# Rework of the quantise-and-store tail: fewer passes per piece, new staging places and load order for x, output stores split over two queues

A Trainium2 kernel in raw Bass, reviewed for correctness before it was run.

## The reference

~~~python
import numpy as np
import jax
import jax.numpy as jnp
def _softmax(x, axis=-1):
    return jax.nn.softmax(x, axis=axis)
def _gelu(x):
    return jax.nn.gelu(x, approximate=True)
def _silu(x):
    return jax.nn.silu(x)
def _sigmoid(x):
    return jax.nn.sigmoid(x)
def _layernorm(x, axis=-1, eps=1e-05):
    m = jnp.mean(x, axis=axis, keepdims=True)
    v = jnp.var(x, axis=axis, keepdims=True)
    return (x - m) / jnp.sqrt(v + eps)
def _scatter_add(tgt, idx, src, axis=0):
    return tgt.at[idx].add(src)
def _segment_sum(src, seg, n):
    return jax.ops.segment_sum(src, seg, n)
kernel_name = 'mk_adaln_ffn_d1_seqx_r4_644fcb'
def setup_inputs(seed: int=0):
    np.random.seed(seed)
    _w = jnp.asarray
    def _rec_inputs():
        import jax
        import jax.numpy as jnp
        _rk = jax.random.key(seed)
        x = -7.109e-05 + 0.9999 * jax.random.normal(jax.random.fold_in(_rk, 1), (128, 64, 512), jnp.float32)
        _lenS = 64 - jax.random.randint(jax.random.fold_in(_rk, 7), (128,), 0, max(1, 64 // 4) + 1, jnp.int32)
        _lenS2 = 64 - jax.random.randint(jax.random.fold_in(_rk, 8), (128,), 0, max(1, 64 // 4) + 1, jnp.int32)
        itok_B_1_198 = jax.random.randint(jax.random.fold_in(_rk, 11), (128,), 1, 199, jnp.int32)
        return (x, itok_B_1_198)
    x, itok_B_1_198 = _rec_inputs()
    def _L0_cond_setup():
        import jax, jax.numpy as jnp
        import numpy as np
        B, C, T = (128, 64, 512)
        S, D = (200, 64)
        key = jax.random.key(seed)
        k1, k2, k3 = jax.random.split(key, 3)
        x = jax.random.normal(k1, (B, C, T), dtype=jnp.float32)
        conditions = jax.random.randint(k2, (B,), 0, S, dtype=jnp.int64)
        weights = jax.random.normal(k3, (S, C, D), dtype=jnp.float32) / jnp.sqrt(jnp.float32(C))
        return {'x': x, 'conditions': conditions, 'weights': weights}
    _L0_cond_all = _L0_cond_setup()
    _L0_cond_in = {k: v for k, v in _L0_cond_all.items() if k in ('weights',)}
    del _L0_cond_all
    def _L0_ffn_setup():
        import jax, jax.numpy as jnp
        import numpy as np
        THRESHOLD = 0.05
        ACT_BITS = 4
        QMAX = 2 ** (ACT_BITS - 1) - 1
        EPS = 1e-08
        def ternarize(W, threshold):
            absW = jnp.abs(W)
            delta = threshold * jnp.max(absW)
            mask = absW > delta
            n = jnp.maximum(jnp.sum(mask), 1)
            alpha = jnp.sum(jnp.where(mask, absW, 0.0)) / n
            Wt = alpha * jnp.sign(W) * mask
            return W + jax.lax.stop_gradient(Wt - W)
        def ternary_linear(x, W, b, threshold=THRESHOLD):
            Wq = ternarize(W, threshold)
            return jnp.einsum('bsd,hd->bsh', x, Wq) + b
        def fp4_activation(x):
            scale = jnp.max(jnp.abs(x)) / QMAX + EPS
            q = jnp.clip(jnp.round(x / scale), -QMAX, QMAX) * scale
            return x + jax.lax.stop_gradient(q - x)
        key = jax.random.key(seed)
        k1, k2, k3, k4, k5 = jax.random.split(key, 5)
        B, S, D, H = (2, 1024, 512, 2048)
        x = jax.random.normal(k1, (B, S, D), dtype=jnp.float32)
        W1 = jax.random.normal(k2, (H, D), dtype=jnp.float32) * (1.0 / np.sqrt(D))
        b1 = jax.random.normal(k3, (H,), dtype=jnp.float32) * 0.02
        W2 = jax.random.normal(k4, (D, H), dtype=jnp.float32) * (1.0 / np.sqrt(H))
        b2 = jax.random.normal(k5, (D,), dtype=jnp.float32) * 0.02
        return {'x': x, 'W1': W1, 'b1': b1, 'W2': W2, 'b2': b2}
    _L0_ffn_all = _L0_ffn_setup()
    _L0_ffn_in = {k: v for k, v in _L0_ffn_all.items() if k in ('W1', 'b1', 'W2', 'b2')}
    del _L0_ffn_all
    return {'x': x, 'itok_B_1_198': itok_B_1_198, 'L0_cond_weights': _L0_cond_in['weights'], 'L0_ffn_W1': _L0_ffn_in['W1'], 'L0_ffn_b1': _L0_ffn_in['b1'], 'L0_ffn_W2': _L0_ffn_in['W2'], 'L0_ffn_b2': _L0_ffn_in['b2']}
def reference(x, itok_B_1_198, L0_cond_weights, L0_ffn_W1, L0_ffn_b1, L0_ffn_W2, L0_ffn_b2):
    import jax
    import jax.numpy as jnp
    def _L0_cond_ref(x, conditions, weights):
        import jax, jax.numpy as jnp
        import numpy as np
        B, C, T = (128, 64, 512)
        S, D = (200, 64)
        w = weights[conditions]
        return jnp.einsum('bct,bcd->bdt', x, w)
    def _L0_ffn_ref(x, W1, b1, W2, b2):
        import jax, jax.numpy as jnp
        import numpy as np
        THRESHOLD = 0.05
        ACT_BITS = 4
        QMAX = 2 ** (ACT_BITS - 1) - 1
        EPS = 1e-08
        def ternarize(W, threshold):
            absW = jnp.abs(W)
            delta = threshold * jnp.max(absW)
            mask = absW > delta
            n = jnp.maximum(jnp.sum(mask), 1)
            alpha = jnp.sum(jnp.where(mask, absW, 0.0)) / n
            Wt = alpha * jnp.sign(W) * mask
            return W + jax.lax.stop_gradient(Wt - W)
        def ternary_linear(x, W, b, threshold=THRESHOLD):
            Wq = ternarize(W, threshold)
            return jnp.einsum('bsd,hd->bsh', x, Wq) + b
        def fp4_activation(x):
            scale = jnp.max(jnp.abs(x)) / QMAX + EPS
            q = jnp.clip(jnp.round(x / scale), -QMAX, QMAX) * scale
            return x + jax.lax.stop_gradient(q - x)
        h = ternary_linear(x, W1, b1)
        h = jax.nn.gelu(h, approximate=False)
        y = ternary_linear(h, W2, b2)
        return fp4_activation(y)
    x = x + _L0_ffn_ref(_L0_cond_ref(x, itok_B_1_198, L0_cond_weights), L0_ffn_W1, L0_ffn_b1, L0_ffn_W2, L0_ffn_b2)
    return x
_drawn_inputs = setup_inputs
def setup_inputs(seed=0):
    import zlib
    import numpy as np
    out = dict(_drawn_inputs(seed))
    spreads = {}
    factors = {}
    for name, (base, spread) in spreads.items():
        noise = np.random.default_rng([zlib.crc32(name.encode()), seed]).standard_normal(out[name].shape)
        drawn = base * np.exp(spread * noise) if base else spread * noise
        out[name] = jnp.asarray(drawn.astype(out[name].dtype))
    for name, factor in factors.items():
        out[name] = (out[name] * factor).astype(out[name].dtype)
    return out
~~~

## The kernel before

This version passed the check below.

Parts that the change does not touch are left out, as marked.

~~~python
import concourse.bass as bass
from concourse import mybir
from concourse.alu_op_type import AluOpType as ALU
from contextlib import ExitStack
FP32 = mybir.dt.float32
FP16 = mybir.dt.float16
I32 = mybir.dt.int32
ACT = mybir.ActivationFunctionType
AX = mybir.AxisListType
RMAX = bass.bass_isa.ReduceOp.max
RADD = bass.bass_isa.ReduceOp.add
P = 128
def build(nc, x, cond, wcond, W1, b1, W2, b2, out):
    B, C, T = x.shape
    S = wcond.shape[0]
    H = W1.shape[0]
    ROWS = B * C
    R = 512
    NB = ROWS // R
    RT = R // P
    KT = T // P
    HT = H // P
    WCH = 4
    HC = HT // WCH
    LOADS = 8
    HL = HT // LOADS
    THRESHOLD, QMAX, EPS = 0.05, 7.0, 1e-8
    TOP = float(2 ** 14)
    TINY = float(2.0 ** -100)
    EXPONENT = 0x7F800000
    MAGIC = 1.5 * 2 ** 23
    HB = 4
    BB = R // C
    HALF = BB // 2
    AHEAD = 6
    TURNS2 = {10: (0, 1), 11: (2, 3), 12: (4, 5), 13: (6, 7), 14: (8, 9), 15: (10, 11)}
    TURNED = sum(len(t) for t in TURNS2.values())
    DIRECT = 2
    x_v = x.rearrange("b c t -> (b c) t").rearrange("(n p) t -> p n t", p=P)
    x_cbt = x.rearrange("b c t -> c b t")
    out_v = out.rearrange("b c t -> (b c) t").rearrange("(n p) t -> p n t", p=P)
# ... lines 42 to 45 left out
    with ctx:
        def sb(name, shape, dt):
            return ctx.enter_context(nc.sbuf_tensor(name, shape, dt))
        def pb(name, shape, dt):
            return ctx.enter_context(nc.psum_tensor(name, shape, dt))
        def sem(name):
            return ctx.enter_context(nc.semaphore(name))
        NY = NB - 2
        y = sb("y", [P, NY, RT, T], FP32)
        yx = sb("yx", [P, RT, T], FP32)
        yc = sb("yc", [P, RT, T], FP32)
        wts = sb("wts", [P, 2 * KT * H + 2 * HT * R], FP16)
        T1T = wts[:, 0:KT * H].rearrange("p (k h) -> p k h", k=KT)
        T2T = wts[:, KT * H:2 * KT * H].rearrange("p (j n) -> p j n", j=HT)
        hsp = wts[:, 2 * KT * H:].rearrange("p (a j r) -> p a j r", a=2, j=HT)
        g = sb("g", [P, HB, R], FP32)
        xs = sb("xs", [P, BB, T], FP16)
        b2b = sb("b2b", [P, T], FP32)
        wg = sb("wg", [P, BB, C], FP32)
        ws = sb("ws", [P, 2, BB, C], FP16)
        condb = sb("condb", [P, B], I32)
        idx = sb("idx", [P, B], I32)
        ids = sb("ids", [P, BB], I32)
        ident = sb("ident", [P, P], FP16)
        ident2 = sb("ident2", [P, P], FP16)
        nident = sb("nident", [P, P], FP16)
        idf = sb("idf", [HT, HT], FP32)
        ones = sb("ones", [P, P], FP16)
        b1r = sb("b1r", [HT, P], FP32)
        b1t = sb("b1t", [P, HT], FP32)
        st = sb("st", [P, 128], FP32)
        ymax = sb("ymax", [P, NB * RT], FP32)
        HALVED = (0, 1, 2)
        PIECES = [(b, slice(m, m + 1)) for b in HALVED for m in (0, 1)] + [(b, slice(0, 2)) for b in range(len(HALVED), NB)]
        BY_VECTOR = [1, 3, 5, 6] + list(range(8, len(PIECES), 3))
        def y_of(b):
            return y[:, b, :, :] if b < NY else (yx[:, :, :], psEnd[1])[b - NY]
        def y_piece(b, m):
            return (y_of(b) if b < NY else psEnd[b - NY]).rearrange("p (m n) t -> p m n t", m=2)[:, m, :, :]
        def x_piece(b, m):
            return xtail[b % XS][:, m, :, :]
        def q_piece(n):
            m = PIECES[n][1]
            space = [wg[:, :, :].rearrange("p b d -> p (b d)").bitcast(FP16),
                     ws[:, :, :, :].rearrange("p a b d -> p (a b d)")][n] if n < 2 else \
                y_piece(*PIECES[n - 2]).bitcast(FP16).rearrange("p m n t -> p (m n t)")
            return space[:, 0:(m.stop - m.start) * 2 * T].rearrange("p (m n t) -> p m n t", n=2, t=T)
        xd = yx[:, :, :]
        csp = yc[:, :, :].bitcast(FP16).rearrange("p r t -> p (r t)")\
            .rearrange("p (a k r) -> p a k r", a=2, k=KT)
        def f16(ap):
            return ap.bitcast(FP16).rearrange("p s r t -> p (s r t)")
        w1abs = y[:, 0:4, :, :].rearrange("p s r t -> p (s r) t")
        w1s = y[:, 4:8, :, :].rearrange("p s r t -> p (s r) t")
        w2s = y[:, 8:12, :, :].rearrange("p s r t -> p (s r t)").rearrange("p (n h) -> p n h", n=RT)
        pos1 = f16(y[:, 12:14, :, :]).rearrange("p (j t) -> p j t", j=HT)
        mask1 = hsp[:, 0, :, :]
        tern2 = f16(y[:, 0:2, :, :]).rearrange("p (n h) -> p n h", n=RT)
        neg2 = f16(y[:, 2:4, :, :]).rearrange("p (n h) -> p n h", n=RT)
        dump_v = y[:, 12, :, :].rearrange("p r t -> p (r t)")
        xdirect = [hsp[:, 1, 0:HT // 2, :].rearrange("p j r -> p (j r)").bitcast(FP32).rearrange("p (r t) -> p r t", r=RT),
                   y[:, 4, :, :]]
        wdirect = ws[:, :, :, :].rearrange("p a b d -> p (a b d)").bitcast(FP32)\
            .rearrange("p (r n) -> p r n", r=RT)
        cf = g[:, :, :]
        def place(ap):
            return ap.rearrange("p (m n t) -> p m n t", m=2, n=2)
        t1_rows = T1T.rearrange("p k h -> p (k h)").bitcast(FP32).rearrange("p (m n w t) -> p w m n t", m=2, n=2, t=T)
        rest = wts[:, KT * H:].bitcast(FP32)
        parts = rest.rearrange("p (w m n t) -> p w m n t", w=3, m=4, n=2)
        xtail = [place(xs[:, :, :].rearrange("p b t -> p (b t)").bitcast(FP32)),
                 t1_rows[:, 0, :, :, :], t1_rows[:, 1, :, :, :],
                 place(yc[:, :, :].rearrange("p r t -> p (r t)")),
                 place(yx[:, :, :].rearrange("p r t -> p (r t)")),
                 place(g[:, :, :].rearrange("p j r -> p (j r)"))]
        xtail += [parts[:, w, 0:2, :, :] for w in range(3)]
        xtail += [parts[:, 0:2, 2, :, :], parts[:, 0:2, 3, :, :], parts[:, 2, 2:4, :, :]]
        XS = len(xtail)
        APART = (9, 10)
        idt = xs[:, 0, 0:2 * B].bitcast(I32)
        slots = iter(range(128))
        def stat(n=1):
            s = [next(slots) for _ in range(n)]
            return st[:, s[0]:s[0] + n]
        wm1, wm2 = stat(LOADS), stat(RT)
        mx1, mx1r = stat(2), stat(2)
        mx2, mx2r = stat(), stat()
        dl1, nd1, dl2, nd2 = stat(), stat(), stat(), stat()
        rs1, rs1s, rs1r = stat(WCH), stat(), stat()
        n1, n1c, sm1, alpha1, alpha1p = stat(), stat(), stat(), stat(), stat()
        aw2, at2 = stat(RT), stat(RT)
        sum2, sum2r = stat(2), stat(2)
        xw, xwr, bxw, pxw, rxw, sxw = (stat(2) for _ in range(6))
        cinv = stat(2)
        n2c, alpha2 = stat(), stat()
        pm, ms, mr = stat(KT), stat(2), stat(2)
        bc, pc, rc, s_c = stat(), stat(), stat(), stat()
        bh, bh2, ph, rh, s_h = stat(), stat(), stat(), stat(), stat()
        ascale, yscale = stat(), stat()
        ym, ymr, qs, qi = stat(), stat(), stat(), stat()
        magp, magn, zero, first_gelu = stat(), stat(), stat(), stat()
        ps = pb("ps", [P, HB + 4, T], FP32)
        psH = ps[:, 0:HB, :]
        psC = ps[:, HB:HB + 2, :].rearrange("p i (k r) -> p (i k) r", k=KT // 2)
        psY = ps[:, HB + 2:, :]
        psC0 = psH[:, 0:2, :].rearrange("p i (k r) -> p (i k) r", k=KT // 2)
        psN = ps[:, HB, :]
        psEnd = [ps[:, 0:HB, :], ps[:, HB:, :]]
        cond_loaded, b1_loaded, b2_loaded = sem("cond_loaded"), sem("b1_loaded"), sem("b2_loaded")
        w1_loaded = [sem(f"w1_loaded{c}") for c in range(LOADS)]
        w2_loaded = [sem(f"w2_loaded{c}") for c in range(RT)]
        w_gathered = [sem("w_gathered0"), sem("w_gathered1")]
        pool_waited = sem("pool_waited")
# ... lines 159 to 174 left out
        xw_part, xw_all, xscale_ready = sem("xw_part"), sem("xw_all"), sem("xscale_ready")
        xhi_made, x_split = sem("xhi_made"), sem("x_split")
        c_made, c_copied = sem("c_made"), sem("c_copied")
        cmax_part, cmax_all = sem("cmax_part"), sem("cmax_all")
        cscale_ready, hscale_ready = sem("cscale_ready"), sem("hscale_ready")
        chi_made, c_split = sem("chi_made"), sem("c_split")
        h_summed, g_made, hhi_made, h_split = sem("h_summed"), sem("g_made"), sem("hhi_made"), sem("h_split")
        quarters_used = sem("quarters_used")
        y_moved = sem("y_moved")
        y_summed, y_stored, y_maxed = sem("y_summed"), sem("y_stored"), sem("y_maxed")
        dve_step = sem("dve_step")
        ymax_part, ymax_all, q_ready = sem("ymax_part"), sem("ymax_all"), sem("q_ready")
        xt_loaded = [sem(f"xt_loaded{s}") for s in range(XS)]
        q_rounded_vector = sem("q_rounded_vector")
        place_stored = [sem(f"place_stored{b}") for b in range(NB - XS)]
        q_rounded, q_clipped, q_whole, o_made = sem("q_rounded"), sem("q_clipped"), sem("q_whole"), sem("o_made")
        o_stored = sem("o_stored")
        block = ctx.enter_context(nc.Block())
        @block.sync
        def _(sp):
            def load_direct(b):
                sp.dma_start(xdirect[b], x_v[:, b * RT:(b + 1) * RT, :]).then_inc(xdirect_loaded, 16)
            def load_half(n, first_batch):
                for a in range(2):
                    sp.dma_start(xd[a * C:(a + 1) * C, :, :], x_cbt[:, bass.ds(first_batch, HALF), :])\
                        .then_inc(xd_loaded, 16)
            sp.dma_start(condb[:, :], cond.rearrange("(a b) -> a b", a=1).to_broadcast([P, B])).then_inc(cond_loaded, 16)
            for c in range(LOADS):
                sp.dma_start(w1s[:, c * HL:(c + 1) * HL, :], W1_v[:, c * HL:(c + 1) * HL, :]).then_inc(w1_loaded[c], 16)
            load_direct(0)
            sp.wait_ge(w_gathered[1], 16 * HALF)
            for n in range(RT):
                sp.dma_start(w2s[:, n, :], W2_v[:, n, :]).then_inc(w2_loaded[n], 16)
            load_half(0, DIRECT * BB)
            sp.wait_ge(t1_made, WCH)
            sp.wait_ge(w1abs_made, LOADS)
            load_direct(1)
            with sp.Fori(1, 2 * (NB - DIRECT)) as n:
                sp.wait_ge(x_split, n)
                load_half(n, n * HALF + DIRECT * BB)
            def transfers(b, m):
                cut = [slice(i, i + 1) for i in range(m.start, m.stop)] if b % XS in APART else [m]
                return [(slice(b * RT + 2 * c.start, b * RT + 2 * c.stop), x_piece(b, c)) for c in cut]
            def load_tail(b):
                for rows, to in transfers(b, slice(0, 2)):
                    sp.dma_start(to, x_v[:, rows, :].rearrange("p (m n) t -> p m n t", n=2)).then_inc(xt_loaded[b % XS], 16)
            sp.wait_ge(c_made, 2 * NB)
            load_tail(0)
            sp.wait_ge(h_summed, NB * HT - HT // 2)
            load_tail(1)
            sp.wait_ge(h_summed, NB * HT)
            for b in range(2, 4):
                load_tail(b)
            sp.wait_ge(y_moved, 1)
            sp.wait_ge(y_maxed, (NB - 1) * RT)
            load_tail(4)
            sp.wait_ge(h_split, NB * HT)
            load_tail(5)
            sp.wait_ge(quarters_used, 2)
            for b in range(6, 9):
                load_tail(b)
            sp.wait_ge(quarters_used, 3)
            load_tail(9)
            sp.wait_ge(y_summed, NB * RT)
            for b in range(10, XS):
                load_tail(b)
            for n, (b, m) in enumerate(PIECES):
                sp.wait_ge(o_made, n + 1)
                stored = place_stored[b] if b + XS < NB else o_stored
                for rows, source in transfers(b, m):
                    sp.dma_start(out_v[:, rows, :].rearrange("p (m n) t -> p m n t", n=2), source).then_inc(stored, 16)
                if b >= 1 and m.stop == 2 and b - 1 + XS < NB:
                    sp.wait_ge(place_stored[b - 1], 32 if b - 1 in HALVED else 16)
                    load_tail(b - 1 + XS)
            sp.wait_ge(o_stored, 16 * (XS + len(APART)))
            for b in range(NB - XS):
                sp.wait_ge(place_stored[b], 32 if b in HALVED else 16)
        @block.gpsimd
        def _(pool):
            steps = [0]
            def link(ins):
                steps[0] += 1
                ins.then_inc(pool_step, 1)
                pool.wait_ge(pool_step, steps[0])
            nc.gpsimd.iota(idx[0:C, :], [[0, B]], base=0, channel_multiplier=1)
            link(nc.gpsimd.iota(idx[C:P, :], [[0, B]], base=0, channel_multiplier=1))
            pool.wait_ge(cond_loaded, 16)
            link(nc.gpsimd.tensor_scalar(idt, condb[:, :], 0.0, float(S), ALU.is_lt, ALU.mult))
            link(nc.gpsimd.tensor_tensor(idt, idt, condb[:, :], ALU.add))
            link(nc.gpsimd.tensor_scalar(idt, idt, 0.0, float(S - 1), ALU.max, ALU.min))
            link(nc.gpsimd.tensor_scalar(idt, idt, float(C), None, ALU.mult))
            link(nc.gpsimd.tensor_tensor(idx[:, :], idx[:, :], idt, ALU.add))
            def gather(b, columns, direct=False):
                nc.gpsimd.tensor_copy(ids[:, :], columns).then_inc(ids_made, 1)
                pool.wait_ge(ids_made, b + 1)
                pool.sem_inc(pool_waited, 1)
                for j in range(BB):
                    side = slice(j % 2 * C, (j % 2 + 1) * C)
                    nc.gpsimd.indirect_dma_start(
                        out=wdirect[side, j // 2, side] if direct else wg[:, j, :], out_offset=None, in_=w_rows[:, :],
                        in_offset=bass.IndirectOffsetOnAxis(ap=ids[0:C if direct else P, j:j + 1],
                                                            axis=0)).then_inc(w_gathered[j // HALF], 16)
            pool.wait_ge(diagonal_cleared, 1)
# ... lines 278 to 315 left out
        def _(pe):
# ... lines 317 to 406 left out
            def block_step(i, first_block):
                if not first_block:
                    condition(i + 1, 0)
                second(i, 0, wait_bank=not first_block)
                condition(i + 1, 1, direct=first_block)
                second(i, 1, wait_bank=not first_block)
                for r in range(2, RT):
                    second(i, r)
# ... lines 415 to 419 left out
            def last_second(r, j, last):
# ... lines 421 to 423 left out
                return ins
            pe.wait_ge(y_stored, RT * (NB - 1))
            pe.wait_ge(c_copied, 2 * NB)
            for j in range(3 * HT // 4):
                pe.wait_ge(h_split, HT * (NB - 1) + j + 1)
                for r in range(RT):
                    ins = last_second(r, j, False)
                if j % (HT // 4) == HT // 4 - 1:
                    ins.then_inc(quarters_used, 1)
            for r in range(RT):
                for j in range(3 * HT // 4, HT):
                    if r == 0:
                        pe.wait_ge(h_split, HT * (NB - 1) + j + 1)
                    ins = last_second(r, j, j == HT - 1)
                ins.then_inc(y_summed, 1)
        @block.scalar
        def _(act):
            act.dma_start(b1r[:, :], b1.rearrange("(j p) -> j p", p=P)).then_inc(b1_loaded, 16)
            act.dma_start(b2b[:, :], b2.rearrange("(a n) -> a n", a=1).to_broadcast([P, T])).then_inc(b2_loaded, 16)
            def copy_c(b, half, direct=False):
                act.wait_ge(c_made, 2 * b + half + 1)
                rows = slice(half * HALF * C, (half + 1) * HALF * C)
                bank = psC0 if direct and b == 0 and half == 1 else psC[:, :, :]
                nc.scalar.activation(cf[:, :, rows], bank, ACT.Copy,
                                     scale=1.0 if direct else cinv[:, half:half + 1]).then_inc(c_copied, 1)
            def high_x(n, half):
                act.wait_ge(xscale_ready, n + 1)
                js = slice(half * HALF, (half + 1) * HALF)
                nc.scalar.activation(xs[:, js, :], xd, ACT.Copy, scale=sxw[:, 0:1])
                nc.scalar.activation(ws[:, 0, js, :], wg[:, js, :], ACT.Copy, scale=sxw[:, 1:2]).then_inc(xhi_made, 1)
            def high_c(b):
                act.wait_ge(cscale_ready, b + 1)
                act.wait_ge(c_copied, 2 * b + 2)
                for k in (slice(0, KT // 2), slice(KT // 2, KT)):
                    nc.scalar.activation(csp[:, 0, k, :], cf[:, k, :], ACT.Copy, scale=s_c).then_inc(chi_made, 1)
            def gelu(b, j, wait_slot=True):
                act.wait_ge(h_summed, HT * b + j + 1)
                if wait_slot:
                    act.wait_ge(h_split, HT * b + j - HB + 1)
                nc.scalar.activation(g[:, j % HB, :], psH[:, j % HB, :], ACT.Gelu, bias=b1t[:, j:j + 1],
                                     scale=ascale).then_inc(g_made, 1)
            def high_h(b, j):
                act.wait_ge(g_made, HT * b + j + 1)
                nc.scalar.activation(hsp[:, 0, j, :], g[:, j % HB, :], ACT.Copy, scale=s_h).then_inc(hhi_made, 1)
            def hidden(b, beside):
                act.wait_ge(hscale_ready, b + 1)
                act.wait_ge(c_split, 2 * b + 2)
                for j in range(HT):
                    gelu(b, j, wait_slot=j >= HB)
# ... lines 473 to 476 left out
            def store1(j):
                act.wait_ge(w_turned, j + 1)
                nc.scalar.activation(T1T[:, :, j * P:(j + 1) * P],
                                     psY[:, j % 2, :].rearrange("p (k h) -> p k h", k=KT), ACT.Copy).then_inc(w_stored, 1)
            def store2(j):
                act.wait_ge(w_turned, HT + j + 1)
                nc.scalar.activation(T2T[:, j, :], psY[:, j % 2, :], ACT.Copy).then_inc(w_stored, 1)
            act.wait_ge(zero_made, 1)
            nc.scalar.activation(first_gelu, zero, ACT.Gelu)
            for c in range(LOADS):
                act.wait_ge(w1_loaded[c], 16)
                nc.scalar.activation(w1abs[:, c * HL:(c + 1) * HL, :], w1s[:, c * HL:(c + 1) * HL, :], ACT.Abs)\
                    .then_inc(w1abs_made, 1)
            act.wait_ge(delta1_ready, 1)
            act.wait_ge(w1abs_made, LOADS)
            def relu1(c):
                dump = T2T[:, c * HC:(c + 1) * HC, :]
# ... lines 494 to 504 left out
            for j in range(HC, AHEAD + 1):
                store1(j)
            act.wait_ge(relu_summed, WCH)
            def stores(j):
                if AHEAD + 1 + j < HT:
                    store1(AHEAD + 1 + j)
                for n in TURNS2.get(j, ()):
                    store2(n)
            hidden(0, stores)
            for j in range(TURNED, HT):
                store2(j)
            act.wait_ge(h_split, HT)
            copy_c(1, 0, direct=True)
            act.wait_ge(t2_made, WCH)
            for n in range(RT):
                nc.scalar.activation(neg2[:, n, :], tern2[:, n, :], ACT.Abs, accum_out=at2[:, n:n + 1])\
                    .then_inc(w2_counted, 1)
            def block_step(i, first_block=False, last=False):
                if not first_block:
                    act.wait_ge(h_split, HT * i + HT)
                    copy_c(i + 1, 0)
                copy_c(i + 1, 1, direct=first_block)
                high_c(i + 1)
                if not last:
                    high_x(2 * i, 0)
                hidden(i + 1, lambda j: high_x(2 * i + 1, 1) if j == 5 and not last else None)
            block_step(0, first_block=True)
            with act.Fori(1, NB - 2) as i:
                block_step(i)
            block_step(NB - 2, last=True)
            act.wait_ge(y_stored, RT * (NB - 1))
            nc.scalar.activation(psEnd[0], yx[:, :, :], ACT.Copy).then_inc(y_moved, 1)
            act.wait_ge(q_ready, 1)
            act.wait_ge(y_moved, 1)
            def rounded(n):
                piece_y = y_piece(*PIECES[n])
                nc.scalar.activation(piece_y, piece_y, ACT.Identity, scale=qi, bias=magp).then_inc(q_rounded, 1)
            def whole(n):
                if n in BY_VECTOR:
                    act.wait_ge(q_rounded_vector, BY_VECTOR.index(n) + 1)
                else:
                    act.wait_ge(q_rounded, n + 1 - sum(v < n for v in BY_VECTOR))
                if n >= 2:
                    act.wait_ge(o_made, n - 1)
                nc.scalar.activation(q_piece(n), y_piece(*PIECES[n]), ACT.Identity, bias=magn).then_inc(q_whole, 1)
            rounded(0)
            for n in range(1, len(PIECES)):
                if n not in BY_VECTOR:
                    rounded(n)
                whole(n - 1)
            whole(len(PIECES) - 1)
        @block.vector
        def _(dve):
            steps = [0]
            def link(ins):
                steps[0] += 1
                ins.then_inc(dve_step, 1)
                dve.wait_ge(dve_step, steps[0])
            def bits(ap):
                return ap.bitcast(I32)
            def max_c(b, lk):
                dve.wait_ge(c_copied, 2 * b + 2)
                lk(nc.vector.tensor_reduce(pm, cf, AX.X, ALU.max, apply_absolute_value=True))
                nc.vector.tensor_reduce(ms[:, 0:1], pm, AX.X, ALU.max)
                nc.vector.tensor_reduce(ms[:, 1:2], pm, AX.X, ALU.add).then_inc(cmax_part, 1)
            def scale_c(b, lk):
                dve.wait_ge(cmax_all, b + 1)
                lk(nc.vector.tensor_scalar(bc, mr[:, 0:1], TINY, None, ALU.max))
                lk(nc.vector.tensor_scalar(bits(pc), bits(bc), EXPONENT, None, ALU.bitwise_and))
                lk(nc.vector.reciprocal(rc, pc))
                nc.vector.tensor_scalar(s_c, rc, TOP, None, ALU.mult).then_inc(cscale_ready, 1)
            def scale_h(b, lk):
                lk(nc.vector.tensor_scalar(bh, mr[:, 1:2], alpha1p, mx1r[:, 1:2], ALU.mult, ALU.add))
                lk(nc.vector.tensor_scalar(bh2, bh, TINY, None, ALU.max))
                lk(nc.vector.tensor_scalar(bits(ph), bits(bh2), EXPONENT, None, ALU.bitwise_and))
                lk(nc.vector.reciprocal(rh, ph))
                nc.vector.tensor_scalar(s_h, rh, TOP, None, ALU.mult)
                nc.vector.tensor_scalar(ascale, pc, 1.0 / TOP, alpha1, ALU.mult, ALU.mult).then_inc(hscale_ready, 1)
            def low_c(b):
                dve.wait_ge(cscale_ready, b + 1)
                for h in range(2):
                    dve.wait_ge(chi_made, 2 * b + h + 1)
                    k = slice(h * KT // 2, (h + 1) * KT // 2)
                    nc.vector.scalar_tensor_tensor(out=csp[:, 1, k, :].rearrange("p k r -> p (k r)"),
                                                   in0=cf[:, k, :].rearrange("p k r -> p (k r)"), scalar=s_c,
                                                   in1=csp[:, 0, k, :].rearrange("p k r -> p (k r)"),
                                                   op0=ALU.mult, op1=ALU.subtract).then_inc(c_split, 1)
            def low_h(b, j):
                dve.wait_ge(hhi_made, HT * b + j + 1)
                nc.vector.scalar_tensor_tensor(out=hsp[:, 1, j, :], in0=g[:, j % HB, :], scalar=s_h,
                                               in1=hsp[:, 0, j, :], op0=ALU.mult, op1=ALU.subtract).then_inc(h_split, 1)
            def store_y(b, r, tile_y, bank=None):
                dve.wait_ge(y_summed, RT * b + r + 1)
                nc.vector.scalar_tensor_tensor(out=tile_y, in0=psY[:, r % 2, :] if bank is None else bank, scalar=yscale, in1=b2b[:, :],
                                               op0=ALU.mult, op1=ALU.add).then_inc(y_stored, 1)
            def max_y(b, r, tile_y, slot, wait_last=True):
                dve.wait_ge(y_stored, RT * b + r + 1)
                if wait_last:
                    dve.wait_ge(y_maxed, RT * b + r)
                nc.vector.tensor_reduce(slot, tile_y, AX.X, ALU.max, apply_absolute_value=True).then_inc(y_maxed, 1)
            def ternary2(c):
                hc = slice(c * HC * P, (c + 1) * HC * P)
# ... lines 607 to 609 left out
            def max_xw(n, half, b):
                dve.wait_ge(xd_loaded, 32 * n + 32)
                dve.wait_ge(w_gathered[half], 16 * HALF * b + 16 * HALF)
                js = slice(half * HALF, (half + 1) * HALF)
                nc.vector.tensor_reduce(xw[:, 0:1], xd, AX.XY, ALU.max, apply_absolute_value=True)
                nc.vector.tensor_reduce(xw[:, 1:2], wg[:, js, :], AX.XY, ALU.max, apply_absolute_value=True)\
                    .then_inc(xw_part, 1)
            def scale_xw(n, half, lk):
                dve.wait_ge(xw_all, n + 1)
                lk(nc.vector.tensor_scalar(bxw, xwr, TINY, None, ALU.max))
                lk(nc.vector.tensor_scalar(bits(pxw), bits(bxw), EXPONENT, None, ALU.bitwise_and))
                lk(nc.vector.reciprocal(rxw, pxw))
                nc.vector.tensor_scalar(sxw, rxw, TOP, None, ALU.mult).then_inc(xscale_ready, 1)
                lk(nc.vector.tensor_scalar(cinv[:, half:half + 1], pxw[:, 0:1], 1.0 / TOP, None, ALU.mult))
                lk(nc.vector.tensor_scalar(cinv[:, half:half + 1], cinv[:, half:half + 1], 1.0 / TOP, pxw[:, 1:2],
                                           ALU.mult, ALU.mult))
            def low_x(n, half):
                dve.wait_ge(xhi_made, n + 1)
                dve.wait_ge(xscale_ready, n + 1)
                js = slice(half * HALF, (half + 1) * HALF)
                def flat(ap):
                    return ap.rearrange("p b t -> p (b t)")
                low = flat(xs[C:P, js, :])
                nc.vector.scalar_tensor_tensor(out=low, in0=flat(xd[C:P, :, :]), scalar=sxw[C:P, 0:1], in1=low,
                                               op0=ALU.mult, op1=ALU.subtract)
                nc.vector.scalar_tensor_tensor(out=flat(ws[:, 1, js, :]), in0=flat(wg[:, js, :]), scalar=sxw[:, 1:2],
                                               in1=flat(ws[:, 0, js, :]), op0=ALU.mult, op1=ALU.subtract)\
                    .then_inc(x_split, 1)
            nc.vector.memset(wdirect, 0.0).then_inc(diagonal_cleared, 1)
            nc.vector.memset(magp, MAGIC)
            nc.vector.memset(zero, 0.0).then_inc(zero_made, 1)
            nc.vector.memset(magn, -MAGIC)
            for c in range(LOADS):
                dve.wait_ge(w1_loaded[c], 16)
                last = nc.vector.tensor_reduce(wm1[:, c:c + 1], w1s[:, c * HL:(c + 1) * HL, :], AX.XY, ALU.max,
                                               apply_absolute_value=True)
            link(last)
            dve.wait_ge(b1_turned, 1)
            nc.vector.tensor_copy(b1t[:, :], psY[:, 0, 0:HT]).then_inc(b1_ready, 1)
            dve.wait_ge(b1_ready, 1)
            nc.vector.tensor_reduce(mx1[:, 1:2], b1t[:, :], AX.X, ALU.max, apply_absolute_value=True)
            nc.vector.tensor_reduce(mx1[:, 0:1], wm1, AX.X, ALU.max).then_inc(max1_part, 1)
            dve.wait_ge(max1_all, 1)
            nc.vector.tensor_scalar(dl1, mx1r[:, 0:1], THRESHOLD, None, ALU.mult)
            link(nc.vector.tensor_scalar(nd1, mx1r[:, 0:1], -THRESHOLD, None, ALU.mult))
            dve.sem_inc(delta1_ready, 1)
            def flat1(w, c):
                return w[:, c * HC:(c + 1) * HC, :].rearrange("p j t -> p (j t)")
            def mask_w1(c):
                nc.vector.tensor_scalar(flat1(mask1, c), flat1(w1abs, c), dl1, None, ALU.is_gt)
# ... lines 660 to 674 left out
            dve.wait_ge(relu_summed, WCH)
            nc.vector.tensor_reduce(rs1s, rs1, AX.X, ALU.add).then_inc(sum1_part, 1)
            dve.wait_ge(n1_counted, 1)
            nc.vector.tensor_reduce(n1, psN, AX.X, ALU.add).then_inc(n_read, 1)
            dve.wait_ge(n_read, 1)
            link(nc.vector.tensor_scalar(n1c, n1, 1.0, None, ALU.max))
# ... lines 681 to 691 left out
            link(last)
            nc.vector.tensor_reduce(mx2, wm2, AX.X, ALU.max).then_inc(max2_part, 1)
            low_h(0, 2)
            dve.wait_ge(max2_all, 1)
# ... lines 696 to 707 left out
            dve.wait_ge(w2_counted, RT)
            nc.vector.tensor_reduce(sum2[:, 1:2], at2, AX.X, ALU.add).then_inc(sum2_part, 1)
            dve.wait_ge(sum2_all, 1)
            link(nc.vector.tensor_scalar(n2c, sum2r[:, 1:2], 1.0, None, ALU.max))
# ... lines 712 to 715 left out
            def block_step(i, tile_y, slot, lk, first_block, last_block=False):
                store_y(i, 0, tile_y(0))
                max_y(i, 0, tile_y(0), slot(0), wait_last=not first_block)
                max_c(i + 1, lk)
                scale_c(i + 1, lk)
# ... lines 721 to 744 left out
            def tiles_of(b):
                return lambda r: y_of(b)[:, r, :], lambda r: ymax[:, RT * b + r:RT * b + r + 1]
            block_step(0, *tiles_of(0), link, True)
            STEPS = 19
            start = steps[0] - STEPS
            with dve.Fori(1, NY) as i:
                done = [0]
                def lk(ins):
# ... lines 753 to 757 left out
                assert done[0] == STEPS, done
            steps[0] += STEPS * (NY - 1)
            block_step(NB - 2, *tiles_of(NB - 2), link, False, last_block=True)
            tile_y, slot = tiles_of(NB - 1)
            for r in range(RT):
                store_y(NB - 1, r, tile_y(r), tile_y(r))
                max_y(NB - 1, r, tile_y(r), slot(r))
            dve.wait_ge(y_maxed, RT * NB)
            nc.vector.tensor_reduce(ym, ymax[:, :], AX.X, ALU.max).then_inc(ymax_part, 1)
            dve.wait_ge(ymax_all, 1)
            link(nc.vector.tensor_scalar(qs, ymr, 1.0 / QMAX, EPS, ALU.mult, ALU.add))
            nc.vector.reciprocal(qi, qs).then_inc(q_ready, 1)
            def rounded(n):
                piece_y = y_piece(*PIECES[n])
                nc.vector.tensor_scalar(piece_y, piece_y, qi, MAGIC, ALU.mult, ALU.add).then_inc(q_rounded_vector, 1)
            def clipped(n):
                dve.wait_ge(q_whole, n + 1)
                nc.vector.tensor_scalar(q_piece(n), q_piece(n), QMAX, -QMAX, ALU.min, ALU.max).then_inc(q_clipped, 1)
            def added(n):
                b, m = PIECES[n]
                dve.wait_ge(q_clipped, n + 1)
                dve.wait_ge(xt_loaded[b % XS], (32 if b % XS in APART else 16) * (b // XS + 1))
                nc.vector.scalar_tensor_tensor(out=x_piece(b, m), in0=q_piece(n), scalar=qs, in1=x_piece(b, m),
                                               op0=ALU.mult, op1=ALU.add).then_inc(o_made, 1)
            dve.wait_ge(q_ready, 1)
            for n in range(len(PIECES)):
                if n + 1 in BY_VECTOR:
                    rounded(n + 1)
                clipped(n)
                added(n)
_INS = ['x', 'itok_B_1_198', 'L0_cond_weights', 'L0_ffn_W1', 'L0_ffn_b1', 'L0_ffn_W2', 'L0_ffn_b2']
def kernel(**inputs):
    import numpy as _np
    import concourse.bacc as _bacc
    from concourse import mybir as _mybir
    from concourse.bass_utils import run_bass_kernel_spmd as _run
    nc = _bacc.Bacc("TRN2", target_bir_lowering=False, num_devices=1,
                    dynamic_dma_scratch_size=4096)
    arrays, args = {}, []
    for name in _INS:
        a = _np.ascontiguousarray(inputs[name])
        arrays[f"in_{name}"] = a
        args.append(nc.dram_tensor(f"in_{name}", a.shape, _mybir.dt.from_np(a.dtype), kind="ExternalInput").ap())
    out = nc.dram_tensor("out_0", arrays["in_x"].shape, FP32, kind="ExternalOutput").ap()
    build(nc, *args, out)
    r = _run(nc, [arrays], core_ids=[0])
    return r.results[0]["out_0"]
~~~

## The change

The tail rounds y by adding 1.5·2^23 and then reads the rounded integer straight from the low 16 bits of the fp32 word as int16, so the passes that subtracted the constant and clipped are dropped. Each of the sixteen blocks gets its own place for x. The last four reuse y blocks 0 to 3 once those are consumed, so no load waits for a store. Staging places are cut so that freed quarters of the weight area can be filled sooner. The first block is cut finer, and every second later store is issued from the scalar queue.

~~~diff
--- before.py
+++ after.py
@@ -4,8 +4,9 @@
 from contextlib import ExitStack
 FP32 = mybir.dt.float32
 FP16 = mybir.dt.float16
 I32 = mybir.dt.int32
+I16 = mybir.dt.int16
 ACT = mybir.ActivationFunctionType
 AX = mybir.AxisListType
 RMAX = bass.bass_isa.ReduceOp.max
 RADD = bass.bass_isa.ReduceOp.add
@@ -74,23 +75,29 @@
         b1r = sb("b1r", [HT, P], FP32)
         b1t = sb("b1t", [P, HT], FP32)
         st = sb("st", [P, 128], FP32)
         ymax = sb("ymax", [P, NB * RT], FP32)
-        HALVED = (0, 1, 2)
-        PIECES = [(b, slice(m, m + 1)) for b in HALVED for m in (0, 1)] + [(b, slice(0, 2)) for b in range(len(HALVED), NB)]
-        BY_VECTOR = [1, 3, 5, 6] + list(range(8, len(PIECES), 3))
+        ALL = slice(0, 2)
+        CUT = {0: [(slice(m, m + 1), slice(n, n + 1)) for m in (0, 1) for n in (0, 1)],
+               1: [(slice(m, m + 1), ALL) for m in (0, 1)]}
+        PIECES = [(b, m, n) for b in range(NB) for m, n in CUT.get(b, [(ALL, ALL)])]
+        LAST_OF = {b: i for i, (b, _, _) in enumerate(PIECES)}
+        BY_VECTOR = (0, 1, 3)
+        BY_SCALAR = tuple(range(7, len(PIECES), 2))
+        LEAD = 4
         def y_of(b):
             return y[:, b, :, :] if b < NY else (yx[:, :, :], psEnd[1])[b - NY]
-        def y_piece(b, m):
-            return (y_of(b) if b < NY else psEnd[b - NY]).rearrange("p (m n) t -> p m n t", m=2)[:, m, :, :]
-        def x_piece(b, m):
-            return xtail[b % XS][:, m, :, :]
-        def q_piece(n):
-            m = PIECES[n][1]
-            space = [wg[:, :, :].rearrange("p b d -> p (b d)").bitcast(FP16),
-                     ws[:, :, :, :].rearrange("p a b d -> p (a b d)")][n] if n < 2 else \
-                y_piece(*PIECES[n - 2]).bitcast(FP16).rearrange("p m n t -> p (m n t)")
-            return space[:, 0:(m.stop - m.start) * 2 * T].rearrange("p (m n t) -> p m n t", n=2, t=T)
+        def y_piece(b, m, n):
+            return (y_of(b) if b < NY else psEnd[b - NY]).rearrange("p (m n) t -> p m n t", m=2)[:, m, n, :]
+        def q_piece(b, m, n):
+            return y_piece(b, m, n).bitcast(I16).rearrange("p m n (t w) -> p m n t w", w=2)[:, :, :, :, 0]
+        def x_piece(b, m, n):
+            return xtail[b][:, m, n, :]
+        def transfers(b, m, n):
+            cut = [slice(i, i + 1) for i in range(m.start, m.stop)] if b in APART else [m]
+            return [(slice(b * RT + 2 * c.start + n.start, b * RT + 2 * (c.stop - 1) + n.stop), x_piece(b, c, n), n) for c in cut]
+        def rows_of(view, rows, n):
+            return view[:, rows, :].rearrange("p (m n) t -> p m n t", n=n.stop - n.start)
         xd = yx[:, :, :]
         csp = yc[:, :, :].bitcast(FP16).rearrange("p r t -> p (r t)")\
             .rearrange("p (a k r) -> p a k r", a=2, k=KT)
         def f16(ap):
@@ -117,12 +124,13 @@
                  t1_rows[:, 0, :, :, :], t1_rows[:, 1, :, :, :],
                  place(yc[:, :, :].rearrange("p r t -> p (r t)")),
                  place(yx[:, :, :].rearrange("p r t -> p (r t)")),
                  place(g[:, :, :].rearrange("p j r -> p (j r)"))]
-        xtail += [parts[:, w, 0:2, :, :] for w in range(3)]
-        xtail += [parts[:, 0:2, 2, :, :], parts[:, 0:2, 3, :, :], parts[:, 2, 2:4, :, :]]
+        xtail += [parts[:, 0:2, 0, :, :], parts[:, 2, 0:2, :, :], parts[:, 0:2, 1, :, :]]
+        xtail += [parts[:, 0:2, 2, :, :], parts[:, 2, 2:4, :, :], parts[:, 0:2, 3, :, :]]
+        APART = (6, 8, 9, 11)
         XS = len(xtail)
-        APART = (9, 10)
+        xtail += [place(y[:, b, :, :].rearrange("p r t -> p (r t)")) for b in range(NB - XS)]
         idt = xs[:, 0, 0:2 * B].bitcast(I32)
         slots = iter(range(128))
         def stat(n=1):
             s = [next(slots) for _ in range(n)]
@@ -142,9 +150,9 @@
         bc, pc, rc, s_c = stat(), stat(), stat(), stat()
         bh, bh2, ph, rh, s_h = stat(), stat(), stat(), stat(), stat()
         ascale, yscale = stat(), stat()
         ym, ymr, qs, qi = stat(), stat(), stat(), stat()
-        magp, magn, zero, first_gelu = stat(), stat(), stat(), stat()
+        magp, zero, first_gelu = stat(), stat(), stat()
         ps = pb("ps", [P, HB + 4, T], FP32)
         psH = ps[:, 0:HB, :]
         psC = ps[:, HB:HB + 2, :].rearrange("p i (k r) -> p (i k) r", k=KT // 2)
         psY = ps[:, HB + 2:, :]
@@ -183,13 +191,11 @@
         y_moved = sem("y_moved")
         y_summed, y_stored, y_maxed = sem("y_summed"), sem("y_stored"), sem("y_maxed")
         dve_step = sem("dve_step")
         ymax_part, ymax_all, q_ready = sem("ymax_part"), sem("ymax_all"), sem("q_ready")
-        xt_loaded = [sem(f"xt_loaded{s}") for s in range(XS)]
-        q_rounded_vector = sem("q_rounded_vector")
-        place_stored = [sem(f"place_stored{b}") for b in range(NB - XS)]
-        q_rounded, q_clipped, q_whole, o_made = sem("q_rounded"), sem("q_clipped"), sem("q_whole"), sem("o_made")
-        o_stored = sem("o_stored")
+        xt_loaded = [sem(f"xt_loaded{b}") for b in range(NB)]
+        q_rounded_vector, q_rounded, o_made = sem("q_rounded_vector"), sem("q_rounded"), sem("o_made")
+        o_stored, o_stored_scalar = sem("o_stored"), sem("o_stored_scalar")
         block = ctx.enter_context(nc.Block())
         @block.sync
         def _(sp):
             def load_direct(b):
@@ -211,14 +217,11 @@
             load_direct(1)
             with sp.Fori(1, 2 * (NB - DIRECT)) as n:
                 sp.wait_ge(x_split, n)
                 load_half(n, n * HALF + DIRECT * BB)
-            def transfers(b, m):
-                cut = [slice(i, i + 1) for i in range(m.start, m.stop)] if b % XS in APART else [m]
-                return [(slice(b * RT + 2 * c.start, b * RT + 2 * c.stop), x_piece(b, c)) for c in cut]
             def load_tail(b):
-                for rows, to in transfers(b, slice(0, 2)):
-                    sp.dma_start(to, x_v[:, rows, :].rearrange("p (m n) t -> p m n t", n=2)).then_inc(xt_loaded[b % XS], 16)
+                for rows, to, n in transfers(b, ALL, ALL):
+                    sp.dma_start(to, rows_of(x_v, rows, n)).then_inc(xt_loaded[b], 16)
             sp.wait_ge(c_made, 2 * NB)
             load_tail(0)
             sp.wait_ge(h_summed, NB * HT - HT // 2)
             load_tail(1)
@@ -229,27 +232,28 @@
             sp.wait_ge(y_maxed, (NB - 1) * RT)
             load_tail(4)
             sp.wait_ge(h_split, NB * HT)
             load_tail(5)
+            sp.wait_ge(quarters_used, 1)
+            load_tail(6)
             sp.wait_ge(quarters_used, 2)
-            for b in range(6, 9):
-                load_tail(b)
+            load_tail(7)
+            load_tail(8)
             sp.wait_ge(quarters_used, 3)
             load_tail(9)
             sp.wait_ge(y_summed, NB * RT)
-            for b in range(10, XS):
-                load_tail(b)
-            for n, (b, m) in enumerate(PIECES):
-                sp.wait_ge(o_made, n + 1)
-                stored = place_stored[b] if b + XS < NB else o_stored
-                for rows, source in transfers(b, m):
-                    sp.dma_start(out_v[:, rows, :].rearrange("p (m n) t -> p m n t", n=2), source).then_inc(stored, 16)
-                if b >= 1 and m.stop == 2 and b - 1 + XS < NB:
-                    sp.wait_ge(place_stored[b - 1], 32 if b - 1 in HALVED else 16)
-                    load_tail(b - 1 + XS)
-            sp.wait_ge(o_stored, 16 * (XS + len(APART)))
-            for b in range(NB - XS):
-                sp.wait_ge(place_stored[b], 32 if b in HALVED else 16)
+            load_tail(10)
+            load_tail(11)
+            stores = 0
+            for i, (b, m, n) in enumerate(PIECES):
+                sp.wait_ge(o_made, i + 1)
+                if i not in BY_SCALAR:
+                    for rows, source, cols in transfers(b, m, n):
+                        sp.dma_start(rows_of(out_v, rows, cols), source).then_inc(o_stored, 16)
+                        stores += 1
+                if i == LAST_OF[b] and b < NB - XS:
+                    load_tail(b + XS)
+            sp.wait_ge(o_stored, 16 * stores)
         @block.gpsimd
         def _(pool):
             steps = [0]
             def link(ins):
@@ -535,25 +539,24 @@
             act.wait_ge(y_stored, RT * (NB - 1))
             nc.scalar.activation(psEnd[0], yx[:, :, :], ACT.Copy).then_inc(y_moved, 1)
             act.wait_ge(q_ready, 1)
             act.wait_ge(y_moved, 1)
-            def rounded(n):
-                piece_y = y_piece(*PIECES[n])
-                nc.scalar.activation(piece_y, piece_y, ACT.Identity, scale=qi, bias=magp).then_inc(q_rounded, 1)
-            def whole(n):
-                if n in BY_VECTOR:
-                    act.wait_ge(q_rounded_vector, BY_VECTOR.index(n) + 1)
-                else:
-                    act.wait_ge(q_rounded, n + 1 - sum(v < n for v in BY_VECTOR))
-                if n >= 2:
-                    act.wait_ge(o_made, n - 1)
-                nc.scalar.activation(q_piece(n), y_piece(*PIECES[n]), ACT.Identity, bias=magn).then_inc(q_whole, 1)
-            rounded(0)
-            for n in range(1, len(PIECES)):
-                if n not in BY_VECTOR:
-                    rounded(n)
-                whole(n - 1)
-            whole(len(PIECES) - 1)
+            stores = 0
+            def store(i):
+                act.wait_ge(o_made, i + 1)
+                for rows, source, cols in transfers(*PIECES[i]):
+                    act.dma_start(rows_of(out_v, rows, cols), source).then_inc(o_stored_scalar, 16)
+            for i, piece in enumerate(PIECES):
+                if i not in BY_VECTOR:
+                    nc.scalar.activation(y_piece(*piece), y_piece(*piece), ACT.Identity, scale=qi, bias=magp).then_inc(q_rounded, 1)
+                if i - LEAD in BY_SCALAR:
+                    store(i - LEAD)
+                    stores += len(transfers(*PIECES[i - LEAD]))
+            for i in range(len(PIECES) - LEAD, len(PIECES)):
+                if i in BY_SCALAR:
+                    store(i)
+                    stores += len(transfers(*PIECES[i]))
+            act.wait_ge(o_stored_scalar, 16 * stores)
         @block.vector
         def _(dve):
             steps = [0]
             def link(ins):
@@ -637,9 +640,8 @@
                     .then_inc(x_split, 1)
             nc.vector.memset(wdirect, 0.0).then_inc(diagonal_cleared, 1)
             nc.vector.memset(magp, MAGIC)
             nc.vector.memset(zero, 0.0).then_inc(zero_made, 1)
-            nc.vector.memset(magn, -MAGIC)
             for c in range(LOADS):
                 dve.wait_ge(w1_loaded[c], 16)
                 last = nc.vector.tensor_reduce(wm1[:, c:c + 1], w1s[:, c * HL:(c + 1) * HL, :], AX.XY, ALU.max,
                                                apply_absolute_value=True)
@@ -766,26 +768,27 @@
             nc.vector.tensor_reduce(ym, ymax[:, :], AX.X, ALU.max).then_inc(ymax_part, 1)
             dve.wait_ge(ymax_all, 1)
             link(nc.vector.tensor_scalar(qs, ymr, 1.0 / QMAX, EPS, ALU.mult, ALU.add))
             nc.vector.reciprocal(qi, qs).then_inc(q_ready, 1)
-            def rounded(n):
-                piece_y = y_piece(*PIECES[n])
-                nc.vector.tensor_scalar(piece_y, piece_y, qi, MAGIC, ALU.mult, ALU.add).then_inc(q_rounded_vector, 1)
-            def clipped(n):
-                dve.wait_ge(q_whole, n + 1)
-                nc.vector.tensor_scalar(q_piece(n), q_piece(n), QMAX, -QMAX, ALU.min, ALU.max).then_inc(q_clipped, 1)
-            def added(n):
-                b, m = PIECES[n]
-                dve.wait_ge(q_clipped, n + 1)
-                dve.wait_ge(xt_loaded[b % XS], (32 if b % XS in APART else 16) * (b // XS + 1))
-                nc.vector.scalar_tensor_tensor(out=x_piece(b, m), in0=q_piece(n), scalar=qs, in1=x_piece(b, m),
+            def rounded(i):
+                nc.vector.tensor_scalar(y_piece(*PIECES[i]), y_piece(*PIECES[i]), qi, MAGIC, ALU.mult, ALU.add)\
+                    .then_inc(q_rounded_vector, 1)
+            def added(i):
+                b = PIECES[i][0]
+                if i in BY_VECTOR:
+                    dve.wait_ge(q_rounded_vector, BY_VECTOR.index(i) + 1)
+                else:
+                    dve.wait_ge(q_rounded, i + 1 - sum(v < i for v in BY_VECTOR))
+                dve.wait_ge(xt_loaded[b], 32 if b in APART else 16)
+                nc.vector.scalar_tensor_tensor(out=x_piece(*PIECES[i]), in0=q_piece(*PIECES[i]), scalar=qs, in1=x_piece(*PIECES[i]),
                                                op0=ALU.mult, op1=ALU.add).then_inc(o_made, 1)
             dve.wait_ge(q_ready, 1)
-            for n in range(len(PIECES)):
-                if n + 1 in BY_VECTOR:
-                    rounded(n + 1)
-                clipped(n)
-                added(n)
+            for i in range(len(PIECES)):
+                if i == 0:
+                    rounded(0)
+                if i + 1 in BY_VECTOR:
+                    rounded(i + 1)
+                added(i)
 _INS = ['x', 'itok_B_1_198', 'L0_cond_weights', 'L0_ffn_W1', 'L0_ffn_b1', 'L0_ffn_W2', 'L0_ffn_b2']
 def kernel(**inputs):
     import numpy as _np
     import concourse.bacc as _bacc
~~~

## The check

The check is the build for the chip, then a run in the instruction-level simulator with its race detector on. The run must end, and the outputs must be finite and agree with the reference within bounds. The ways it can end:

A. it passes
B. a data race: two accesses to the same memory (SBUF, PSUM or DRAM) that nothing orders, a PSUM bank conflict among them
C. a semaphore race: a wait that different increments can meet, or an increment or clear that is not ordered with a wait and can change what the wait sees
D. deadlock or hang: instructions wait on each other for ever, whether the build finds the cycle, the simulator stops, or the run times out
E. NaN or inf turns up in an output or on the way
F. wrong values: finite, but they differ from the reference by more than the check allows
G. a read of memory that was never written or still holds another tile's data, or an access out of bounds
H. the build refuses the kernel: no space, an operand or instruction that the hardware rules do not allow, or a check of the builder such as low-precision accumulation
I. the chip stops the program with an error

## The review, before the run

Constants: NB=16, RT=4, HT=16, XS=12. `PIECES` has 20 entries: block 0 is i=0..3, block 1 is i=4,5, and blocks 2..15 are i=6..19. `BY_SCALAR` is 7,9,…,19, which is blocks 3,5,…,15.

**Int16 view (numerics).** 1.5·2^23 is 0x4B400000, whose low half is zero. Adding integer k leaves k in two's complement in the low 16 bits, and `[:, :, :, :, 0]` takes the low half. Dropping the clip is safe: `qs = ymr/7 + EPS`, so |y·qi| is 7 at most up to rounding and rounds to 7. The old path subtracted the same constant, so q is unchanged.

**Operand rules.** `added` has in0 int16 with step 2, and in1 and out fp32. The old code already mixed fp16 with fp32. For blocks 14 and 15, in0 lies in PSUM. The Trainium skill's PSUM page allows VectorE to read any dtype at element alignment, and in1 is in SBUF, so there is one PSUM input. Writes to PSUM stay fp32.

Block 2 is now handled whole on `t1_rows[:, 1]`, with strides 2048,1024,1. Its m and n merge into 4×512. q merges into 2048 elements of step 2. No operand needs more dimensions than the earlier block 9 did.

**Quarter reuse.** In `parts`, w=0 is T2T, w=1 is hsp[0], w=2 is hsp[1], and m is a group of four j.
- Place 6 (w 0:2, m 0) loads at `quarters_used` 1.
- Places 7 (hsp[1], m 0:2) and 8 (m 1) load at 2.
- Place 9 (m 2) loads at 3.
- Places 10 and 11 (m 2:4 and m 3) load after `y_summed`.

Each matches the PE loop, which finishes all r of a j before counting the quarter. The scalar and vector users of hsp are covered by the earlier `sp.wait_ge(h_split, NB * HT)`.

**Places 12..15 are y[0..3].** Sync issues `load_tail(b + XS)` after `o_made` reaches `LAST_OF[b]`+1, which is 4, 6, 7, 8. Vector adds in order, and each add waits for its rounding, so both the in-place write and the int16 read are finished. The stores of blocks 0..3 read xs, T1T and yc, not y, so no store needs a wait.

**Counts.**
- `q_rounded`: scalar skips 0,1,3. Piece 2 waits for 1, piece 4 for 2, piece 19 for 17, all exact.
- `q_rounded_vector`: pieces 0,1,3 wait for 1,2,3. Vector issues rounded(0), rounded(1), added(0), added(1), rounded(3), added(2), added(3).
- `xt_loaded[b]`: `APART` = (6,8,9,11) are exactly the places spanning two w. They make two transfers and the wait is 32; the others use 16. Each block has its own semaphore.
- Stores: sync makes 15 (blocks 6 and 8 twice) and waits for 240. Scalar makes 9 (blocks 9 and 11 twice) and waits for 144.

**Rows.** Piece (0, m1, n0) gives rows 2..3, ALL/ALL gives 4b..4b+4, and apart halves give 0..2 and 2..4. Output is covered once, with no overlap between queues.

**Deadlock.** Scalar stores i−4 after rounding i. That needs only added(i−4), hence roundings already issued. Pieces 17 and 19 are stored after the loop. Sync issues the loads for blocks 12..15 by i=7, before anything waits for pieces 16..19. Sync never waits on scalar stores, so no cycle exists.

**PSUM banks.** Scalar rounds block 14 in banks 0–3, then block 15 in banks 4–7. Vector reads each only after its `q_rounded`. While it reads 0–3, scalar is on 4–7. PE is finished.

**Names.** The scalar body rebinds `stores` to 0 after `hidden(0, stores)` has already used the function. `magn` has no shown reader left. `xtail` is extended after `XS = len(xtail)`, so XS stays 12. The semaphore total drops by one.

Least trust: `q_piece` for blocks 14 and 15, a step-2 int16 view of PSUM that the earlier version never used. The stated read rules permit it.

Chances: A 90%, B 2%, C 1%, D 1%, E 0.5%, F 2%, G 0.5%, H 2.5%, I 0.5%.

Forecast: A

## The result

The version passed the check. It also gave the right result on a Trainium2 chip.

## Why

The version passed the check and gave the right result on a chip. No run with a part left out is shown, so what follows is traced from the printed code. The slips named below were not run.

**Reading the integer out of the float.** `MAGIC = 1.5 * 2 ** 23` is 0x4B400000, so its low 16 bits are zero and one unit in the last place is 1. Adding +7 ends in 0x0007. Adding −7 gives 0x4B3FFFF9, whose low half is 0xFFF9, which is −7 as int16. `[:, :, :, :, 0]` selects that low half. Index 1 would select 0x4B40 or 0x4B3F and give wrong values. The clip may go because `qs` is the global maximum over 7 plus EPS, so `y * qi` is at most about 7 in magnitude and does not round past 7.

**Loading over the weight area.** A quarter is counted by `if j % (HT // 4) == HT // 4 - 1: ins.then_inc(quarters_used, 1)`, after all RT rows of four j. Each m of `parts` is 1024 fp32 words, which is four j of 512 fp16 values. Place 6 is m 0 of T2T and hsp[0] and needs one quarter. Places 7 and 8 reach m 1 and need two, and place 9 needs three. Places 10 and 11 touch the fourth quarter and follow `sp.wait_ge(y_summed, NB * RT)`. Loading place 8 after one quarter could overwrite operands that PE still had to read.

**Loading over y.** Places 12 to 15 are y[0] to y[3]. Sync passes `sp.wait_ge(o_made, i + 1)` with i = 3, 5, 6, 7 before `load_tail(b + XS)`. The count `o_made` comes from the add, which is the last reader of the rounded y. That add had itself waited for the rounding. The stores of blocks 0 to 3 read xs, T1T and yc, so they need not be finished. Loading y[0] after its first cut would have raced with the three cuts left.

**Rounding on two engines.** Scalar skips pieces 0, 1 and 3 and makes 17 increments. The wait `i + 1 - sum(v < i for v in BY_VECTOR)` asks for 17 at the last piece. One more would never be met. The vector's own roundings are waited for through `q_rounded_vector`. The Trainium skill's page on VectorE perf modes says that the flush between two vector instructions does not make a read after a write safe, so these waits matter.

**Waiting scalar queue.** In code order, scalar issues rounding i before it waits in `store(i - LEAD)`. The wait needs adds up to i − 4, whose roundings by scalar precede it; vector makes the other three itself. Sync has issued the last of the reuse loads at i = 7, and sync never waits for a store by scalar. There is no cycle.

**Counts at the end.** Sync makes 13 stores plus one extra for each of blocks 6 and 8, so 15 transfers and a wait for 240. Scalar makes 7 plus one extra for each of blocks 9 and 11, so 9 and 144. Both waits count through `transfers`, the function that cuts the DMAs. The load wait of 32 or 16 uses the same `APART`.

**PSUM.** Blocks 14 and 15 lie in banks 0–3 and 4–7. In the tail, vector's add reads each only after scalar's rounding of it.

The evidence does not settle which single wait of the new version is indispensable, since no run without one of them is shown. It also says nothing on the body of `last_second` beyond the printed lines.

## On a chip

A simulator pass leaves open whether silicon reads a step-2 int16 view of fp32 words in PSUM as the simulator does, and whether real timing exposes an ordering gap. The Trainium skill's page on the Partial Sum Buffer allows VectorE to read any dtype at a multiple of its element size, and the right result on a chip agrees with it. The chip result shown does not prove every timing.

## The review in hindsight

The forecast was right. The deciding step was the reuse of y: the review worked out that `o_made` must reach 4, 6, 7 and 8 before the four late loads. It also noted that "the stores of blocks 0..3 read xs, T1T and yc, not y", so removing the waits on `place_stored` opens no gap. The quarter table for places 6 to 11 and the counts of 17, 240 and 144 closed the other large risks.

It put the least trust in the int16 view of PSUM and supported it with the read rule, which the run bore out.

One remark was right but is not what the counts rest on: that `APART` matches the places spanning two w. The number of transfers and the wait both derive from `APART`, so they would agree for another choice too. Whether an uncut place would build was not run.

## What to carry to other kernels

When staging buffers are cut anew or laid over consumed data, list each place's bytes, the last reader or writer of those bytes on each engine, and the semaphore that it raises. Before a store loses its wait, check that no later write, by a load or by an engine, lands on the bytes it reads, and that the end of the kernel still waits for it. When work is split between engines, recount each semaphore from the lists that define the split, up to the last piece. When an integer is read from the bits of a float, write out the word for the largest positive and negative value.
